# A change to a kernel

A Trainium2 kernel in Tile. Each change is traced through the code before it is run; then its result is given, and at the end why.

## The inputs

The reference program's inputs, by name, type and shape:

~~~text
L0_attn_x: float32 [4, 2048, 256]
L0_attn_Wqkv: float32 [768, 256]
L0_attn_bqkv: float32 [768]
L0_attn_Wpre: float32 [16, 16]
L0_attn_Wpost: float32 [16, 16]
L0_attn_Wout: float32 [256, 256]
L0_attn_bout: float32 [256]
L0_ffn_ln_gamma: float32 [256]
L0_ffn_ln_beta: float32 [256]
L0_ffn_mu: float32 [256, 16, 16]
L0_ffn_scale: float32 [1]
L0_ffn_w1: float32 [16, 256, 64]
L0_ffn_b1: float32 [16, 64]
L0_ffn_w2: float32 [16, 64, 256]
L0_ffn_b2: float32 [16, 256]
~~~

## The kernel

This version passes the check below.

~~~python
from contextlib import ExitStack
import numpy as np
import concourse.bass as bass
import concourse.tile as tile
from concourse import mybir
from concourse.bass import ts
from concourse.masks import make_identity
from concourse._compat import with_exitstack
F32 = mybir.dt.float32
AF = mybir.ActivationFunctionType
ALU = mybir.AluOpType
AX = mybir.AxisListType
P = 128
HEADS = 16
HEAD_DIM = 16
SCALE = HEAD_DIM ** -0.5
LN_EPS = 1e-5
NORM_EPS = 1e-12
@with_exitstack
def kernel_body(
    ctx: ExitStack,
    tc: tile.TileContext,
    x: bass.AP,
    wqkvT: bass.AP,
    bqkv: bass.AP,
    wpre: bass.AP,
    wpost: bass.AP,
    woutT: bass.AP,
    bout: bass.AP,
    gamma: bass.AP,
    beta: bass.AP,
    mu: bass.AP,
    scale: bass.AP,
    w1: bass.AP,
    b1: bass.AP,
    w2: bass.AP,
    b2: bass.AP,
    rope: bass.AP,
    out: bass.AP,
):
    nc = tc.nc
    B, N, D = x.shape
    NT = N // P
    KC = D // P
    HD = HEAD_DIM
    HH = HD // 2
    ES = mu.shape[1]
    E, _, H = w1.shape
    S = ES // E
    NP = E // 2
    HALF = N // 2
    IB = P // HEADS
    GI = 64
    HC = HEADS // KC
    ROWS = 12
    HP = HEADS // 2
    QN = N // 4
    NB = GI // IB
    HT = NT // 2
    IQ = IB // 2
    const = ctx.enter_context(tc.tile_pool(name="const", bufs=1))
    seq = ctx.enter_context(tc.tile_pool(name="seq", bufs=1))
    work = ctx.enter_context(tc.tile_pool(name="work", bufs=2))
    small = ctx.enter_context(tc.tile_pool(name="small", bufs=4))
    def row_const(ap, n, name):
        t = const.tile([P, n], F32, tag=name, name=name)
        nc.scalar.dma_start(t, ap.partition_broadcast(P))
        return t
    wmix_sb = const.tile([P, 2 * HEADS], F32, tag="wmix", name="wmix_sb")
    nc.gpsimd.memset(wmix_sb, 0.0)
    wpre_h = wpre.rearrange("(r a d) g -> a r d g", a=2, d=HD)
    for r in range(P // HP):
        i, h = divmod(r % 4, 2)
        nc.scalar.dma_start(
            wmix_sb[r * HP : (r + 1) * HP, i * HEADS : (i + 1) * HEADS], wpre_h[h, :, 0, :]
        )
    wblk_sb = const.tile([P, HEADS, IB], F32, tag="wblk", name="wblk_sb")
    nc.gpsimd.memset(wblk_sb, 0.0)
    for i in range(IB):
        nc.scalar.dma_start(
            wblk_sb[i * HEADS : (i + 1) * HEADS, :, i], wpost.rearrange("(h g) -> h g", g=HEADS)
        )
    wquad_sb = const.tile([P, HEADS, IQ], F32, tag="wquad", name="wquad_sb")
    nc.vector.tensor_add(wquad_sb, wblk_sb[:, :, :IQ], wblk_sb[:, :, IQ:])
    wout_sb = const.tile([P, KC, D], F32, tag="wout", name="wout_sb")
    nc.scalar.dma_start(wout_sb, woutT.rearrange("(c p) n -> p c n", p=P))
    bout_sb = row_const(bout, D, "bout_sb")
    scale_sb = row_const(scale, 1, "scale_sb")
    b1_sb = const.tile([P, NP], F32, tag="b1", name="b1_sb")
    nc.scalar.dma_start(b1_sb, b1)
    ident = const.tile([P, P], F32, tag="ident", name="ident")
    make_identity(nc, ident)
    eps_sb = const.tile([P, 1], F32, tag="eps", name="eps_sb")
    nc.gpsimd.memset(eps_sb, LN_EPS)
    nc.vector.tensor_scalar_mul(wmix_sb, wmix_sb, SCALE)
    odd4 = const.tile([P, 4], F32, tag="odd4", name="odd4")
    nc.gpsimd.memset(odd4, 1.0)
    nc.gpsimd.affine_select(
        out=odd4, in_=odd4, compare_op=ALU.is_ge, fill=0.0,
        base=-HD, pattern=[[-32, 4]], channel_multiplier=1,
    )
    nc.gpsimd.affine_select(
        out=odd4, in_=odd4, compare_op=ALU.is_ge, fill=0.0,
        base=31, pattern=[[32, 4]], channel_multiplier=-1,
    )
    odd1 = const.tile([P, 1], F32, tag="odd1", name="odd1")
    nc.vector.tensor_reduce(odd1, odd4, AX.X, ALU.max)
    hmask = const.tile([P, 2], F32, tag="hmask", name="hmask")
    nc.vector.tensor_scalar(hmask[:, 0:1], odd1, -1.0, 1.0, ALU.mult, ALU.add)
    nc.vector.tensor_copy(hmask[:, 1:2], odd1)
    odd = const.tile([P, KC, GI], mybir.dt.int32, tag="odd", name="odd")
    nc.vector.tensor_copy(odd, odd1.unsqueeze(2).to_broadcast([P, KC, GI]))
    psum = {}
    def carve(room, *shapes):
        at, parts = 0, []
        for shape in shapes:
            n = int(np.prod(shape))
            part = room[:, at : at + n]
            if len(shape) == 2:
                part = part.rearrange("p (a c) -> p a c", c=shape[1])
            elif len(shape) == 3:
                part = part.rearrange("p (a c d) -> p a c d", c=shape[1], d=shape[2])
            parts.append(part)
            at += n
        return parts
    def k2(shape, name):
        return work.tile(shape, F32, tag="rows", name=name, bufs=ROWS)
    def evac(i, dst, src):
        if i % 2 == 0:
            nc.vector.tensor_copy(dst, src)
        else:
            nc.scalar.copy(dst, src)
    def exp_rows(lhs, rhs, e, name):
        halves, m2 = [], small.tile([P, 2], F32, tag="m2", name=f"m2_{name}")
        for j in range(2):
            pl = psum["l"].tile([P, HALF], F32, tag="l", name=f"l_{name}_{j}")
            for c in range(KC):
                for n0 in range(0, HALF, 512):
                    n1 = min(n0 + 512, HALF)
                    nc.tensor.matmul(
                        pl[:, n0:n1],
                        lhs[:, c, :],
                        rhs[:, c, j * HALF + n0 : j * HALF + n1],
                        start=(c == 0),
                        stop=(c == KC - 1),
                    )
            nc.vector.tensor_reduce(m2[:, j : j + 1], pl, AX.X, ALU.max, negate=True)
            halves.append(pl)
        m = small.tile([P, 1], F32, tag="m", name=f"m_{name}")
        nc.vector.tensor_tensor(m, m2[:, 0:1], m2[:, 1:2], ALU.min)
        z2 = small.tile([P, 2], F32, tag="z2", name=f"z2_{name}")
        for j, pl in enumerate(halves):
            nc.scalar.activation(
                e[:, ts(j, HALF)], pl, AF.Exp, bias=m, accum_out=z2[:, j : j + 1]
            )
        rz = small.tile([P, 1], F32, tag="rz", name=f"rz_{name}")
        nc.vector.tensor_add(rz, z2[:, 0:1], z2[:, 1:2])
        nc.vector.reciprocal(rz, rz)
        return e, rz
    def times_rows(e, v, name):
        po = psum["t"].tile([P, 512], F32, tag="t", name=f"o_{name}")
        G = 4
        def turn(g):
            pt = psum["t"].tile([P, G, P], F32, tag="t", name=f"t_{name}_{g}")
            for k in range(G):
                nc.tensor.transpose(pt[:, k, :], e[:, ts(g * G + k, P)], ident)
            et = k2([P, G, P], f"et_{name}_{g}")
            evac(g, et, pt)
            return et
        et = turn(0)
        for g in range(NT // G):
            nxt = turn(g + 1) if (g + 1) * G < NT else None
            for k in range(G):
                t = g * G + k
                nc.tensor.matmul(
                    po[:, :D], et[:, k, :], v[:, t, :], start=(t == 0), stop=(t == NT - 1)
                )
            et = nxt
        return po
    def norm_stats(src, t, st):
        nc.vector.bn_stats(st[:, t, :], src)
    def norm_finish(st, name):
        mv = small.tile([P, NT, 2], F32, tag="mv", name=f"mv_{name}", bufs=2)
        for t in range(NT):
            nc.vector.bn_aggr(mv[:, t, :], st[:, t, :])
        rstd = small.tile([P, NT], F32, tag="rstd", name=f"rstd_{name}", bufs=2)
        nc.scalar.activation(rstd, mv[:, :, 1], AF.Sqrt, bias=eps_sb)
        nc.vector.reciprocal(rstd, rstd)
        return mv, rstd
    def norm_apply(dst, src, mv, rstd, t):
        nc.vector.tensor_scalar(
            dst, src, mv[:, t, 0:1], rstd[:, t : t + 1], ALU.subtract, ALU.mult
        )
    def new_stats(name):
        return small.tile([P, NT, 6], F32, tag="st", name=f"st_{name}", bufs=2)
    def load_x(b, t, xt):
        nc.sync.dma_start(xt, x[b, ts(t, P), :])
        return xt
    def qkv(b):
        room = work.tile([P, HT * HEADS * GI], F32, tag="aT0", name=f"wq_{b}", bufs=1)
        wqkv_sb, bqkv_sb, rope_sb = carve(room, [KC, 3 * D], [3 * D], [NT, 4 * HH])
        nc.scalar.dma_start(wqkv_sb, wqkvT.rearrange("(c p) n -> p c n", p=P))
        nc.scalar.dma_start(bqkv_sb, bqkv.partition_broadcast(P))
        nc.scalar.dma_start(rope_sb, rope.rearrange("(t p) k -> p t k", p=P))
        qT = seq.tile([P, NT, KC, P], F32, tag="qT", name=f"qT_{b}")
        kT = seq.tile([P, KC, N], F32, tag="kT", name=f"kT_{b}")
        v = seq.tile([P, NT, D], F32, tag="v", name=f"v_{b}")
        def project(t):
            xt = load_x(b, t, k2([P, D], f"x_{b}_{t}"))
            px = psum["t"].tile([P, 4, P], F32, tag="t", name=f"px_{b}_{t}")
            for c in range(KC):
                nc.tensor.transpose(px[:, c, :], xt[:, ts(c, P)], ident)
            xT = k2([P, KC, P], f"xT_{b}_{t}")
            nc.scalar.copy(xT, px[:, :KC, :])
            pqk = psum["t"].tile([P, 512], F32, tag="t", name=f"pqk_{b}_{t}")
            pv = psum["t"].tile([P, 512], F32, tag="t", name=f"pv_{b}_{t}")
            for c in range(KC):
                nc.tensor.matmul(
                    pqk[:, : 2 * D], xT[:, c, :], wqkv_sb[:, c, : 2 * D],
                    start=(c == 0), stop=(c == KC - 1),
                )
            for c in range(KC):
                nc.tensor.matmul(
                    pv[:, :D], xT[:, c, :], wqkv_sb[:, c, 2 * D :],
                    start=(c == 0), stop=(c == KC - 1),
                )
            qk = k2([P, 2 * HEADS, 2, HH], f"qk_{b}_{t}")
            nc.vector.tensor_add(
                qk.rearrange("p h a d -> p (h a d)"), pqk[:, : 2 * D], bqkv_sb[:, : 2 * D]
            )
            nc.vector.tensor_add(v[:, t, :], pv[:, :D], bqkv_sb[:, 2 * D :])
            cc = rope_sb[:, t, : 2 * HH].unsqueeze(1).to_broadcast([P, 2 * HEADS, 2 * HH])
            ss = [
                rope_sb[:, t, (2 + a) * HH : (3 + a) * HH].unsqueeze(1).to_broadcast([P, 2 * HEADS, HH])
                for a in range(2)
            ]
            r = k2([P, 2 * HEADS, 2, HH], f"r_{b}_{t}")
            s = k2([P, 2 * HEADS, 2, HH], f"s_{b}_{t}")
            nc.vector.tensor_mul(
                r.rearrange("p h a d -> p h (a d)"), qk.rearrange("p h a d -> p h (a d)"), cc
            )
            for a in range(2):
                nc.gpsimd.tensor_mul(s[:, :, a, :], qk[:, :, 1 - a, :], ss[a])
            nc.vector.tensor_add(r, r, s)
            return r.rearrange("p h a d -> p (h a d)")
        def turn(t, r):
            pr = psum["t"].tile([P, 4, P], F32, tag="t", name=f"pr_{b}_{t}")
            for c in range(2 * KC):
                nc.tensor.transpose(pr[:, c, :], r[:, ts(c, P)], ident)
            nc.vector.tensor_copy(qT[:, t], pr[:, :KC, :])
            nc.scalar.copy(kT[:, :, ts(t, P)], pr[:, KC:, :])
        r = project(0)
        for t in range(NT):
            nxt = project(t + 1) if t + 1 < NT else None
            turn(t, r)
            r = nxt
        return qT, kT, v
    def attention(b, y, qT, kT, v):
        keep = tc.keep_in_program_order
        def matmul(*args, **kw):
            keep(nc.tensor.matmul(*args, **kw))
        st = new_stats(f"a{b}")
        n_pairs = N // (2 * IB)
        state = {}
        raws = {}
        def pair_of_banks(name):
            return psum["a"].tile([P, 2 * 512], F32, tag="a", name=name)
        def pair_q(n):
            qb = work.tile([P, KC, 2, 4, 2, 2, 2], F32, tag="qb", name=f"qb_{b}_{n}", bufs=3)
            t, t0 = divmod(n * 2 * IB, P)
            for g in range(2):
                for x in range(2):
                    d = 2 * x + g
                    for s0, s1 in ((0, 4 - d), (4 - d, 4)):
                        if s0 == s1:
                            continue
                        i0 = t0 + x * IB + (s0 + d) % 4 * 2
                        i1 = i0 + (s1 - s0) * 2
                        shape = [P, KC, i1 - i0, 2]
                        nc.gpsimd.tensor_tensor(
                            qb[:, :, g, s0:s1, :, :, x].rearrange("p c s i h -> p c (s i) h"),
                            qT[:, t, :, i0:i1].unsqueeze(3).to_broadcast(shape),
                            hmask.unsqueeze(1).unsqueeze(1).to_broadcast(shape),
                            ALU.mult,
                        )
            return qb
        def raw_banks(n, c):
            if c == 0:
                raws[n] = {
                    "qb": pair_q(n),
                    "from": work.tile([P, HP, QN], F32, tag="raw", name=f"raw_{b}_{n}"),
                }
            qb = raws[n]["qb"]
            prs = []
            for r in range(4):
                if r % 2 == 0:
                    pr = pair_of_banks(f"s_{b}_{n}_{c}_{r}")
                prs.append(pr[:, ts(r % 2, QN)])
                rows = slice(32 * r, 32 * (r + 1))
                for q in range(4):
                    matmul(
                        prs[r][32 * q : 32 * (q + 1), :],
                        qb[rows, c, q % 2].rearrange("p s i h x -> p (s i h x)"),
                        kT[rows, c, ts(q, QN)],
                        start=True,
                        stop=True,
                    )
            raw = raws[n]["from"]
            return [lambda eng, r=r: eng(raw[:, 4 * c + r, :], prs[r]) for r in range(4)]
        def raw_rows(n):
            raw = raws[n]["from"]
            for j in range(2):
                raws[n][j] = [
                    work.tile([P, HALF], F32, tag="rows", name=f"rows_{b}_{n}_{j}_{x}", bufs=ROWS)
                    for x in range(2)
                ]
            for x in range(2):
                for q in range(2):
                    for j in range(2):
                        p0 = 32 * (2 * j + q)
                        keep(nc.sync.dma_start(raws[n][j][x][:, ts(q, QN)], raw[p0 + x : p0 + 32 : 2]))
        def logits(n, j):
            if j == 0:
                state[n] = {
                    "m2": small.tile([P, 2, 2], F32, tag="m2", name=f"m2_{b}_{n}"),
                    "z2": small.tile([P, 2, 2], F32, tag="z2", name=f"z2_{b}_{n}"),
                }
            s = state[n]
            pls = [pair_of_banks(f"l_{b}_{n}_{j}_{x}") for x in range(2)]
            for x in range(2):
                for h in range(2):
                    for q in range(4):
                        c = (q + 2 * x + h) % 4
                        matmul(
                            pls[x][32 * c : 32 * (c + 1), ts(h, 512)],
                            wmix_sb[32 * q : 32 * (q + 1), :],
                            raws[n][j][x][32 * q : 32 * (q + 1), ts(h, 512)],
                            start=True,
                            stop=True,
                        )
            s["l", j] = pls
            s["e", j] = raws[n][j]
            if j == 1:
                raws.pop(n)
        def top(n, j, x):
            s = state[n]
            keep(
                nc.vector.tensor_reduce(
                    s["m2"][:, x, j : j + 1], s["l", j][x], AX.X, ALU.max, negate=True
                )
            )
        def expo(n, j, x):
            s = state[n]
            keep(
                nc.scalar.activation(
                    s["e", j][x], s["l", j][x], AF.Exp,
                    bias=s["m2"][:, x, j : j + 1], accum_out=s["z2"][:, x, j : j + 1],
                )
            )
        def shares(n):
            s = state[n]
            m2 = s["m2"]
            m = small.tile([P, 2, 1], F32, tag="m", name=f"m_{b}_{n}")
            keep(nc.vector.tensor_tensor(m, m2[:, :, 0:1], m2[:, :, 1:2], ALU.min))
            f = small.tile([P, 2, 2], F32, tag="f", name=f"f_{b}_{n}")
            keep(nc.vector.tensor_tensor(f, m.to_broadcast([P, 2, 2]), m2, ALU.subtract))
            keep(nc.scalar.activation(f, f, AF.Exp))
            s["f"] = f
        def weights(n):
            s = state[n]
            f = s["f"]
            zf = small.tile([P, 2, 2], F32, tag="zf", name=f"zf_{b}_{n}")
            keep(nc.vector.tensor_tensor(zf, f, s["z2"], ALU.mult))
            z = small.tile([P, 2, 1], F32, tag="rz", name=f"z_{b}_{n}")
            keep(nc.vector.tensor_tensor(z, zf[:, :, 0:1], zf[:, :, 1:2], ALU.add))
            keep(nc.vector.reciprocal(z, z))
            keep(nc.vector.tensor_tensor(f, f, z.to_broadcast([P, 2, 2]), ALU.mult))
            s["w"] = []
            for x, blk in enumerate((wquad_sb, wblk_sb)):
                shape = [P, 2, blk.shape[1] * blk.shape[2]]
                w = work.tile(shape, F32, tag=f"w{x}", name=f"w{x}_{b}_{n}", bufs=2)
                nc.gpsimd.tensor_tensor(
                    w,
                    blk.rearrange("p g i -> p (g i)").unsqueeze(1).to_broadcast(shape),
                    f[:, x, :].unsqueeze(2).to_broadcast(shape),
                    ALU.mult,
                )
                s["w"].append(w)
        aT = {}
        def mix(n, j):
            s = state[n]
            grp, k = divmod(2 * n, NB)
            if k == 0:
                aT[grp, j] = work.tile(
                    [P, HT, HEADS, GI], F32, tag=f"aT{j}", name=f"aT_{b}_{grp}_{j}", bufs=1
                )
            at = aT[grp, j]
            e, w = s["e", j], [w[:, j, :] for w in s["w"]]
            pts = [pair_of_banks(f"t_{b}_{n}_{j}_{x}") for x in (1, 0)][::-1]
            def quads():
                for a in range(HT):
                    for r in range(2):
                        for c in range(2):
                            k0, o0 = a * P + 64 * c, r * 512 + a * HEADS * IQ
                            matmul(
                                pts[0][64 * c : 64 * (c + 1), o0 : o0 + HEADS * IQ],
                                e[0][64 * r : 64 * (r + 1), k0 : k0 + 64],
                                w[0][64 * r : 64 * (r + 1)],
                                start=True, stop=True,
                            )
            def full(a0, a1):
                for a in range(a0, a1):
                    matmul(pts[1][:, ts(a, P)], e[1][:, ts(a, P)], w[1], start=True, stop=True)
            def copy(eng, x, r):
                tiles, i0, ni = (
                    (slice(0, HT), k * IB + r * IQ, IQ) if x == 0 else (ts(r, HT // 2), (k + 1) * IB, IB)
                )
                dst = at[:, tiles, :, i0 : i0 + ni]
                src = pts[x][:, ts(r, 512)]
                eng(dst, src.rearrange("p (a g i) -> p a g i", a=dst.shape[1], g=HEADS))
            return quads, full, copy
        outT, xs, todo = {}, {}, []
        def values(grp, j):
            at = aT.pop((grp, j))
            po = pair_of_banks(f"o_{b}_{grp}_{j}").rearrange("p (f n) -> p f n", f=KC)
            po = po[:, :, : 2 * GI].rearrange("p f (a i) -> p f a i", a=2)
            def part(a0, a1):
                for a in range(a0, a1):
                    for hf in range(KC):
                        for c in range(4):
                            g0 = 2 * (4 * hf + c)
                            matmul(
                                po[32 * c : 32 * (c + 1), hf].rearrange("p a i -> p (a i)"),
                                v[:, j * HT + a, g0 * HD : (g0 + 2) * HD],
                                at[:, a, g0 : g0 + 2, :].rearrange("p a i -> p (a i)"),
                                start=(a == 0),
                                stop=(a == HT - 1),
                            )
            def copy():
                it, half = divmod(grp, P // GI)
                if half == 0 and j == 0:
                    outT[it] = work.tile([P, KC, P], F32, tag="ao", name=f"aoT_{b}_{it}", bufs=1)
                dst = outT[it][:, :, ts(half, GI)]
                own = dst
                if j == 1:
                    own = work.tile([P, KC, GI], F32, tag="ao1", name=f"ao1_{b}_{grp}", bufs=1)
                keep(nc.vector.tensor_copy(own, po[:, :, 0, :]))
                keep(nc.vector.copy_predicated(own, odd, po[:, :, 1, :]))
                if j == 1:
                    keep(nc.vector.tensor_add(dst, dst, own))
                    if half == P // GI - 1:
                        todo.append(it)
                elif half == P // GI - 1:
                    xt = work.tile([P, D], F32, tag="x", name=f"xr_{b}_{it}", bufs=1)
                    xs[it] = load_x(b, it, xt)
                    nc.gpsimd.tensor_add(xt, xt, bout_sb)
            return part, copy
        def finish(it):
            oT = outT.pop(it)
            pz = pair_of_banks(f"pz_{b}_{it}")
            for c in range(KC):
                matmul(
                    pz[:, :D], oT[:, c, :], wout_sb[:, c, :], start=(c == 0), stop=(c == KC - 1)
                )
            keep(nc.vector.tensor_add(y[:, it, :], pz[:, :D], xs.pop(it)))
            keep(nc.vector.bn_stats(st[:, it, :], y[:, it, :]))
        def V(dst, src):
            keep(nc.vector.tensor_copy(dst, src))
        def S_(dst, src):
            keep(nc.scalar.copy(dst, src))
        per = GI // (2 * IB)
        for n in range(2):
            for c in range(KC):
                for f, eng in zip(raw_banks(n, c), (V, S_, V, S_)):
                    f(eng)
            raw_rows(n)
        for n in range(n_pairs + 2):
            cur, nxt, prv = n < n_pairs, n + 2 < n_pairs, 0 < n <= n_pairs
            for j in range(2):
                raw = raw_banks(n + 2, j) if nxt else []
                if cur:
                    logits(n, j)
                while todo:
                    finish(todo.pop())
                grp, late = divmod(2 * n + j - 2 * per - 1, 2 * per)
                val = grp >= 0 and late < 2 and grp < N // GI
                quads, full, t_copy = mix(n - 1, j) if prv else [lambda *args: None] * 3
                part, o_copy = values(grp, late) if val else [lambda *args: None] * 2
                full(0, HT // 2)
                part(0, HT // 2)
                if val:
                    full(HT // 2, 3 * HT // 4)
                    part(HT // 2, HT)
                    full(3 * HT // 4, HT)
                    quads()
                else:
                    quads()
                    full(HT // 2, HT)
                for f, eng in zip(raw, (S_, S_, S_, V)):
                    f(eng)
                if cur:
                    top(n, j, 0)
                    expo(n, j, 0)
                    top(n, j, 1)
                    expo(n, j, 1)
                    if j == 1:
                        shares(n)
                t_copy(V, 1, 0)
                o_copy()
                t_copy(S_, 1, 1)
                t_copy(V, 0, 0)
                t_copy(S_, 0, 1)
                if j == 1:
                    if cur:
                        weights(n)
                    if nxt:
                        raw_rows(n + 2)
                    if prv:
                        state.pop(n - 1)
        while todo:
            finish(todo.pop())
        mv, rstd = norm_finish(st, f"a{b}")
        for t in range(NT):
            norm_apply(y[:, t, :], y[:, t, :], mv, rstd, t)
    def moe(b, y):
        room = work.tile([P, HT * HEADS * GI], F32, tag="aT0", name=f"wm_{b}", bufs=1)
        w1_sb, w2_sb, *es = carve(room, [KC, E, H], [NP, D], *[[N]] * (ES // P))
        for c in range(KC):
            nc.scalar.dma_start(
                w1_sb[:, c], w1[:, c * P : (c + 1) * P, :].rearrange("e p h -> p e h")
            )
        nc.scalar.dma_start(w2_sb, w2.rearrange("r k d -> k r d"))
        room = work.tile([P, HT * HEADS * GI], F32, tag="aT1", name=f"wn_{b}", bufs=1)
        gamma_sb, beta_sb, b2_sb, hd, mun, sq, ones, rmu = carve(
            room, [D], [D], [ES // P, D], [NP, 2 * S], [KC, ES], [KC, ES], [P], [ES]
        )
        nc.scalar.dma_start(gamma_sb, gamma.partition_broadcast(P))
        nc.scalar.dma_start(beta_sb, beta.partition_broadcast(P))
        nc.scalar.dma_start(b2_sb, b2.rearrange("(c p) d -> p c d", p=P))
        nc.gpsimd.memset(hd, 0.0)
        nc.gpsimd.memset(ones, 1.0)
        nc.scalar.dma_start(mun, mu.rearrange("(c p) e -> p c e", p=P))
        st = new_stats(f"m{b}")
        for t in range(NT):
            norm_stats(y[:, t, :], t, st)
        nc.gpsimd.tensor_mul(sq, mun, mun)
        pn = psum["t"].tile([P, 512], F32, tag="t", name=f"pn_{b}")
        for c in range(KC):
            nc.tensor.matmul(pn[:, :ES], ones, sq[:, c], start=(c == 0), stop=(c == KC - 1))
        nc.scalar.activation(rmu, pn[:, :ES], AF.Sqrt)
        nc.vector.tensor_scalar_max(rmu, rmu, NORM_EPS)
        nc.vector.reciprocal(rmu, rmu)
        for c in range(KC):
            nc.vector.tensor_mul(mun[:, c], mun[:, c], rmu)
        mv, rstd = norm_finish(st, f"m{b}")
        xn = seq.tile([P, NT, D], F32, tag="v", name=f"xn_{b}")
        ss = small.tile([P, NT], F32, tag="ss", name=f"ss_{b}", bufs=2)
        for t in range(NT):
            norm_apply(xn[:, t, :], y[:, t, :], mv, rstd, t)
            nc.gpsimd.tensor_mul(xn[:, t, :], xn[:, t, :], gamma_sb)
            nc.gpsimd.tensor_add(xn[:, t, :], xn[:, t, :], beta_sb)
            junk = k2([P, D], f"sq_{b}_{t}")
            nc.scalar.activation(junk, xn[:, t, :], AF.Square, accum_out=ss[:, t : t + 1])
        rn = small.tile([P, NT], F32, tag="rn", name=f"rn_{b}", bufs=2)
        nc.scalar.activation(rn, ss, AF.Sqrt)
        nc.vector.tensor_scalar_max(rn, rn, NORM_EPS)
        nc.vector.reciprocal(rn, rn)
        uT = seq.tile([P, KC, N], F32, tag="kT", name=f"uT_{b}")
        for t in range(NT):
            u = k2([P, D], f"u_{b}_{t}")
            nc.vector.tensor_scalar(
                u, xn[:, t, :], rn[:, t : t + 1], scale_sb, ALU.mult, ALU.mult
            )
            pu = psum["t"].tile([P, 4, P], F32, tag="t", name=f"pu_{b}_{t}")
            for c in range(KC):
                nc.tensor.transpose(pu[:, c, :], u[:, ts(c, P)], ident)
            evac(t, uT[:, :, ts(t, P)], pu[:, :KC, :])
        si = k2([P, ES // P, D], f"si_{b}")
        ers = [exp_rows(mun[:, :, ts(c, P)], uT, es[c], f"d{b}_{c}") for c in range(ES // P)]
        for c, (e, rz) in enumerate(ers):
            po = times_rows(e, xn, f"d{b}_{c}")
            nc.vector.tensor_scalar_mul(si[:, c, :], po[:, :D], rz)
        siT = k2([P, KC, ES], f"siT_{b}")
        for k in range(KC):
            pt = psum["t"].tile([P, 4, P], F32, tag="t", name=f"ps_{b}_{k}")
            for c in range(ES // P):
                nc.tensor.transpose(pt[:, c, :], si[:, c, ts(k, P)], ident)
            evac(k, siT[:, k, :].rearrange("p (c q) -> p c q", q=P), pt[:, : ES // P, :])
        ph = psum["t"].tile([P, 512], F32, tag="t", name=f"ph_{b}")
        for r in range(NP):
            for k in range(KC):
                nc.tensor.matmul(
                    ph[:, ts(r, 2 * S)],
                    w1_sb[:, k, 2 * r : 2 * r + 2, :].rearrange("p e h -> p (e h)"),
                    siT[:, k, ts(r, 2 * S)],
                    start=(k == 0),
                    stop=(k == KC - 1),
                )
        hb = k2([P, NP, 2 * S], f"hb_{b}")
        nc.vector.tensor_add(
            hb,
            ph[:, : NP * 2 * S].rearrange("p (r s) -> p r s", s=2 * S),
            b1_sb.unsqueeze(2).to_broadcast([P, NP, 2 * S]),
        )
        for a in range(2):
            nc.scalar.activation(
                hd[a * H : (a + 1) * H, :, ts(a, S)], hb[a * H : (a + 1) * H, :, ts(a, S)], AF.Gelu
            )
        per = P // (2 * S)
        pso = psum["t"].tile([P, ES // P, D], F32, tag="t", name=f"pso_{b}")
        for r in range(NP):
            a = (r % per) * 2 * S
            nc.tensor.matmul(
                pso[a : a + 2 * S, r // per, :], hd[:, r, :], w2_sb[:, r, :], start=True, stop=True
            )
        so = k2([P, ES // P, D], f"so_{b}")
        nc.vector.tensor_add(so, pso, b2_sb)
        st = new_stats(f"f{b}")
        def slot_weights(t):
            pl = psum["t"].tile([P, 512], F32, tag="t", name=f"pc_{b}_{t}")
            for c in range(KC):
                nc.tensor.matmul(
                    pl[:, :ES], uT[:, c, ts(t, P)], mun[:, c, :], start=(c == 0), stop=(c == KC - 1)
                )
            m = small.tile([P, 1], F32, tag="m", name=f"mc_{b}_{t}")
            nc.vector.tensor_reduce(m, pl[:, :ES], AX.X, ALU.max, negate=True)
            ce = k2([P, ES], f"ce_{b}_{t}")
            z = small.tile([P, 1], F32, tag="zc", name=f"zc_{b}_{t}")
            nc.scalar.activation(ce, pl[:, :ES], AF.Exp, bias=m, accum_out=z)
            rz = small.tile([P, 1], F32, tag="rzc", name=f"rzc_{b}_{t}")
            nc.vector.reciprocal(rz, z)
            return ce, rz
        def combine(t, ce, rz):
            pt = psum["t"].tile([P, 4, P], F32, tag="t", name=f"pct_{b}_{t}")
            for c in range(ES // P):
                nc.tensor.transpose(pt[:, c, :], ce[:, ts(c, P)], ident)
            cT = k2([P, ES // P, P], f"cT_{b}_{t}")
            evac(t, cT, pt[:, : ES // P, :])
            po = psum["t"].tile([P, 512], F32, tag="t", name=f"pf_{b}_{t}")
            for c in range(ES // P):
                nc.tensor.matmul(
                    po[:, :D], cT[:, c, :], so[:, c, :], start=(c == 0), stop=(c == ES // P - 1)
                )
            nc.vector.scalar_tensor_tensor(
                y[:, t, :], po[:, :D], rz, y[:, t, :], ALU.mult, ALU.add
            )
            norm_stats(y[:, t, :], t, st)
        cr = slot_weights(0)
        for t in range(NT):
            nxt = slot_weights(t + 1) if t + 1 < NT else None
            combine(t, *cr)
            cr = nxt
        mv, rstd = norm_finish(st, f"f{b}")
        for t in range(NT):
            norm_apply(y[:, t, :], y[:, t, :], mv, rstd, t)
        q = max(NT // 4, 1)
        for i in range(0, NT, q):
            nc.sync.dma_start(
                out[b, i * P : (i + q) * P, :].rearrange("(t p) d -> p t d", p=P),
                y[:, i : i + q, :],
            )
    def stage_psum(**bufs):
        stack = ExitStack()
        for name, n in bufs.items():
            psum[name] = stack.enter_context(
                tc.tile_pool(name=f"ps_{name}", bufs=n, space=bass.MemoryType.PSUM)
            )
        return stack
    for b in range(B):
        with stage_psum(t=8):
            heads = qkv(b)
        y = heads[0].rearrange("p t c i -> p t (c i)")
        with stage_psum(a=4):
            attention(b, y, *heads)
        with stage_psum(l=2, t=4):
            moe(b, y)
def _rope_table(n):
    inv = np.float32(1.0) / np.float32(10000.0) ** (
        np.arange(0, HEAD_DIM, 2, dtype=np.float32) / np.float32(HEAD_DIM)
    )
    f = (np.arange(n, dtype=np.float32)[:, None] * inv[None, :].astype(np.float32)).astype(np.float64)
    c, s = np.cos(f), np.sin(f)
    return np.concatenate([c, c, -s, s], axis=1).astype(np.float32)
def kernel(**inputs):
    import concourse.bacc as _bacc
    from concourse.bass_utils import run_bass_kernel_spmd as _run
    a = {k: np.asarray(v) for k, v in inputs.items()}
    x = a["L0_attn_x"]
    E, D, H = a["L0_ffn_w1"].shape
    S = a["L0_ffn_mu"].shape[2]
    ins = {
        "x": x,
        "wqkvT": a["L0_attn_Wqkv"].T,
        "bqkv": a["L0_attn_bqkv"],
        "wpre": np.repeat(a["L0_attn_Wpre"].T, HEAD_DIM, axis=0),
        "wpost": a["L0_attn_Wpost"].T.reshape(-1),
        "woutT": a["L0_attn_Wout"].T,
        "bout": a["L0_attn_bout"],
        "gamma": a["L0_ffn_ln_gamma"],
        "beta": a["L0_ffn_ln_beta"],
        "mu": a["L0_ffn_mu"].reshape(D, E * S),
        "scale": a["L0_ffn_scale"],
        "w1": a["L0_ffn_w1"],
        "b1": a["L0_ffn_b1"].reshape(E // 2, 2 * H).T,
        "w2": a["L0_ffn_w2"].reshape(E // 2, 2 * H, D),
        "b2": np.repeat(a["L0_ffn_b2"], S, axis=0),
        "rope": _rope_table(x.shape[1]),
    }
    nc = _bacc.Bacc("TRN2", target_bir_lowering=False, num_devices=1)
    arrays, args = {}, []
    for name, v in ins.items():
        v = np.ascontiguousarray(v)
        arrays[f"in_{name}_dram"] = v
        args.append(
            nc.dram_tensor(f"in_{name}_dram", v.shape, mybir.dt.from_np(v.dtype), kind="ExternalInput").ap()
        )
    args.append(nc.dram_tensor("out_0_dram", x.shape, F32, kind="ExternalOutput").ap())
    with tile.TileContext(nc) as tc:
        kernel_body(tc, *args)
    r = _run(nc, [arrays], core_ids=[0])
    return r.results[0]["out_0_dram"]
~~~

## The check

Each version is built for the chip and then run in the instruction-level simulator with its race detector on. The run must end, and the outputs must be finite and agree with the reference within bounds. A version can fail by a data race, a semaphore race, a deadlock, NaN or inf, wrong values, a read of memory that it has not written, or a refusal by the build. The simulator fills memory that was never written with NaN and refuses most reads of bytes that still belong to an earlier tile. Tile gives a tile its slot at its first write; tiles of one tag take their slots in the order in which the code first writes them, while other ready work may be reordered; a deadlock over slots is found when the kernel is built.

## Change 1, to the kernel above

~~~diff
--- before.py
+++ after.py
@@ -291,22 +291,22 @@
                     "from": work.tile([P, HP, QN], F32, tag="raw", name=f"raw_{b}_{n}"),
                 }
             qb = raws[n]["qb"]
-            prs = []
+            prs = [pair_of_banks(f"s_{b}_{n}_{c}_{u}") for u in range(2)]
             for r in range(4):
-                if r % 2 == 0:
-                    pr = pair_of_banks(f"s_{b}_{n}_{c}_{r}")
-                prs.append(pr[:, ts(r % 2, QN)])
                 rows = slice(32 * r, 32 * (r + 1))
                 for q in range(4):
                     matmul(
-                        prs[r][32 * q : 32 * (q + 1), :],
+                        prs[r // 2][32 * q : 32 * (q + 1), ts(r % 2, QN)],
                         qb[rows, c, q % 2].rearrange("p s i h x -> p (s i h x)"),
                         kT[rows, c, ts(q, QN)],
                         start=True,
                         stop=True,
                     )
             raw = raws[n]["from"]
-            return [lambda eng, r=r: eng(raw[:, 4 * c + r, :], prs[r]) for r in range(4)]
+            def copy(eng, u):
+                r = 4 * c + 2 * u
+                eng(raw[:, r : r + 2, :].rearrange("p r k -> p (r k)"), prs[u])
+            return copy
         def raw_rows(n):
             raw = raws[n]["from"]
             for j in range(2):
@@ -375,8 +375,8 @@
             keep(nc.vector.tensor_tensor(z, zf[:, :, 0:1], zf[:, :, 1:2], ALU.add))
             keep(nc.vector.reciprocal(z, z))
             keep(nc.vector.tensor_tensor(f, f, z.to_broadcast([P, 2, 2]), ALU.mult))
-            s["w"] = []
-            for x, blk in enumerate((wquad_sb, wblk_sb)):
+            s["w"] = {}
+            for x, blk in ((1, wblk_sb), (0, wquad_sb)):
                 shape = [P, 2, blk.shape[1] * blk.shape[2]]
                 w = work.tile(shape, F32, tag=f"w{x}", name=f"w{x}_{b}_{n}", bufs=2)
                 nc.gpsimd.tensor_tensor(
@@ -385,7 +385,7 @@
                     f[:, x, :].unsqueeze(2).to_broadcast(shape),
                     ALU.mult,
                 )
-                s["w"].append(w)
+                s["w"][x] = w
         aT = {}
         def mix(n, j):
             s = state[n]
@@ -395,47 +395,49 @@
                     [P, HT, HEADS, GI], F32, tag=f"aT{j}", name=f"aT_{b}_{grp}_{j}", bufs=1
                 )
             at = aT[grp, j]
-            e, w = s["e", j], [w[:, j, :] for w in s["w"]]
+            e, w = s["e", j], {x: w[:, j, :] for x, w in s["w"].items()}
             pts = [pair_of_banks(f"t_{b}_{n}_{j}_{x}") for x in (1, 0)][::-1]
-            def quads():
-                for a in range(HT):
-                    for r in range(2):
-                        for c in range(2):
-                            k0, o0 = a * P + 64 * c, r * 512 + a * HEADS * IQ
-                            matmul(
-                                pts[0][64 * c : 64 * (c + 1), o0 : o0 + HEADS * IQ],
-                                e[0][64 * r : 64 * (r + 1), k0 : k0 + 64],
-                                w[0][64 * r : 64 * (r + 1)],
-                                start=True, stop=True,
-                            )
-            def full(a0, a1):
-                for a in range(a0, a1):
-                    matmul(pts[1][:, ts(a, P)], e[1][:, ts(a, P)], w[1], start=True, stop=True)
-            def copy(eng, x, r):
-                tiles, i0, ni = (
-                    (slice(0, HT), k * IB + r * IQ, IQ) if x == 0 else (ts(r, HT // 2), (k + 1) * IB, IB)
-                )
-                dst = at[:, tiles, :, i0 : i0 + ni]
-                src = pts[x][:, ts(r, 512)]
-                eng(dst, src.rearrange("p (a g i) -> p a g i", a=dst.shape[1], g=HEADS))
-            return quads, full, copy
+            for a in range(HT):
+                matmul(pts[1][:, ts(a, P)], e[1][:, ts(a, P)], w[1], start=True, stop=True)
+            for a in range(HT):
+                for r in range(2):
+                    for c in range(2):
+                        k0, o0 = a * P + 64 * c, r * 512 + a * HEADS * IQ
+                        matmul(
+                            pts[0][64 * c : 64 * (c + 1), o0 : o0 + HEADS * IQ],
+                            e[0][64 * r : 64 * (r + 1), k0 : k0 + 64],
+                            w[0][64 * r : 64 * (r + 1)],
+                            start=True, stop=True,
+                        )
+            def copy(eng, x):
+                dst = at[:, :, :, (k + x) * IB : (k + x + 1) * IB]
+                if x == 0:
+                    eng(
+                        dst.rearrange("p a g (r i) -> p r (a g) i", i=IQ),
+                        pts[0].rearrange("p (r t i) -> p r t i", r=2, i=IQ),
+                    )
+                else:
+                    eng(
+                        dst.rearrange("p a g i -> p (a g) i"),
+                        pts[1].rearrange("p (t i) -> p t i", i=IB),
+                    )
+            return copy
         outT, xs, todo = {}, {}, []
         def values(grp, j):
             at = aT.pop((grp, j))
             po = pair_of_banks(f"o_{b}_{grp}_{j}").rearrange("p (f n) -> p f n", f=KC)
             po = po[:, :, : 2 * GI].rearrange("p f (a i) -> p f a i", a=2)
-            def part(a0, a1):
-                for a in range(a0, a1):
-                    for hf in range(KC):
-                        for c in range(4):
-                            g0 = 2 * (4 * hf + c)
-                            matmul(
-                                po[32 * c : 32 * (c + 1), hf].rearrange("p a i -> p (a i)"),
-                                v[:, j * HT + a, g0 * HD : (g0 + 2) * HD],
-                                at[:, a, g0 : g0 + 2, :].rearrange("p a i -> p (a i)"),
-                                start=(a == 0),
-                                stop=(a == HT - 1),
-                            )
+            for a in range(HT):
+                for hf in range(KC):
+                    for c in range(4):
+                        g0 = 2 * (4 * hf + c)
+                        matmul(
+                            po[32 * c : 32 * (c + 1), hf].rearrange("p a i -> p (a i)"),
+                            v[:, j * HT + a, g0 * HD : (g0 + 2) * HD],
+                            at[:, a, g0 : g0 + 2, :].rearrange("p a i -> p (a i)"),
+                            start=(a == 0),
+                            stop=(a == HT - 1),
+                        )
             def copy():
                 it, half = divmod(grp, P // GI)
                 if half == 0 and j == 0:
@@ -454,7 +456,7 @@
                     xt = work.tile([P, D], F32, tag="x", name=f"xr_{b}_{it}", bufs=1)
                     xs[it] = load_x(b, it, xt)
                     nc.gpsimd.tensor_add(xt, xt, bout_sb)
-            return part, copy
+            return copy
         def finish(it):
             oT = outT.pop(it)
             pz = pair_of_banks(f"pz_{b}_{it}")
@@ -469,35 +471,27 @@
         def S_(dst, src):
             keep(nc.scalar.copy(dst, src))
         per = GI // (2 * IB)
+        none = lambda *args: None
         for n in range(2):
             for c in range(KC):
-                for f, eng in zip(raw_banks(n, c), (V, S_, V, S_)):
-                    f(eng)
+                raw_copy = raw_banks(n, c)
+                raw_copy(S_, 0)
+                raw_copy(V, 1)
             raw_rows(n)
         for n in range(n_pairs + 2):
             cur, nxt, prv = n < n_pairs, n + 2 < n_pairs, 0 < n <= n_pairs
             for j in range(2):
-                raw = raw_banks(n + 2, j) if nxt else []
+                raw_copy = raw_banks(n + 2, j) if nxt else none
                 if cur:
                     logits(n, j)
+                t_copy = mix(n - 1, j) if prv else none
                 while todo:
                     finish(todo.pop())
                 grp, late = divmod(2 * n + j - 2 * per - 1, 2 * per)
                 val = grp >= 0 and late < 2 and grp < N // GI
-                quads, full, t_copy = mix(n - 1, j) if prv else [lambda *args: None] * 3
-                part, o_copy = values(grp, late) if val else [lambda *args: None] * 2
-                full(0, HT // 2)
-                part(0, HT // 2)
-                if val:
-                    full(HT // 2, 3 * HT // 4)
-                    part(HT // 2, HT)
-                    full(3 * HT // 4, HT)
-                    quads()
-                else:
-                    quads()
-                    full(HT // 2, HT)
-                for f, eng in zip(raw, (S_, S_, S_, V)):
-                    f(eng)
+                o_copy = values(grp, late) if val else none
+                raw_copy(S_, 0)
+                raw_copy(V, 1)
                 if cur:
                     top(n, j, 0)
                     expo(n, j, 0)
@@ -505,14 +499,12 @@
                     expo(n, j, 1)
                     if j == 1:
                         shares(n)
-                t_copy(V, 1, 0)
+                t_copy(V, 1)
+                t_copy(S_, 0)
+                if cur and j == 1:
+                    weights(n)
                 o_copy()
-                t_copy(S_, 1, 1)
-                t_copy(V, 0, 0)
-                t_copy(S_, 0, 1)
                 if j == 1:
-                    if cur:
-                        weights(n)
                     if nxt:
                         raw_rows(n + 2)
                     if prv:
~~~

### Trace

1. The hunks, in order.
- `raw_banks`: both `s_` tiles are taken as `prs`. The return value is one `copy(eng, u)` that moves a whole 1024-column PSUM tile (tag "a") into two rows of `raw`.
- `weights`: `s["w"]` becomes a dict, and x=1 is built before x=0 (tags w1, w0).
- `mix`: the matmuls are traced inside the call, `t` x=1 then `t` x=0. `copy(eng, x)` moves a whole tile into `aT`.
- `values`: the matmuls are traced inside the call, and it returns `copy` alone.
- Prologue: raw copies become S_ for u=0 and V for u=1.
- Main loop: `mix(n - 1, j)` moves ahead of the `finish` loop, `values` follows `finish`, and the raw copies are S_ 0 and V 1. `t_copy` is V for x=1 and S_ for x=0. `weights` moves before `o_copy`.

2. Sizes. `ts(h, 512)` for h=0,1 on a row of HALF columns gives HALF=1024, N=2048, QN=512, NT=16, HT=8. `n_pairs` = 2048/16 = 128. GI=64 and IB=8 give per=4. A tile of tag "a" is [128, 1024] fp32 = 4 KiB, two banks. `stage_psum(a=4)` therefore fills all 8 banks with 4 slots.

3. Are the indices of `raw_banks` right? Old tile r//2, half r%2 went to `raw[:, 4c + r, :]`. New r = 4c+2u covers rows 4c+2u and 4c+2u+1, with source columns 0:512 and 512:1024. Rows of `raw` are contiguous at QN, so `(r k)` merges. `prs[r // 2][..., ts(r % 2, QN)]` keeps each matmul in one bank. The values are unchanged.

4. Is the `t` x=0 copy the same mapping? Quads write column r*512 + a*64 + g*4 + i. The source view `(r t i)` with t = a*16+g gives r*512 + t*4 + i, which agrees. In the destination, a has step 1024 and g has step 64, and 16*64 = 1024, so `(a g)` merges. The shape is [128, 2, 128, 4] on both sides. For x=1, the source is a*128 + g*8 + i = t*8 + i, and the destination columns are (k+1)*8 to (k+2)*8, as before. VectorE and ScalarE may both read PSUM and write SBUF. This closes.

5. Does the dict break a reader of `s["w"]`? `mix` reads it with `.items()` and uses w[0], w[1]. `weights(n-1)` ran one trip earlier at j=1. Each w tag has 2 buffers, and the writer for n only waits on readers of n-2, whose `mix` ended in trip n-1. This closes.

6. Slots in the prologue. Each `raw_banks` takes two of four slots, freed by S_ 0 and V 1. No cycle arises.

7. Slots in an ordinary trip, for example n=4, j=0. The PE order kept by `matmul` is s0, s1, l0, l1, t1, t0. The first four fill the pool. t1 needs s0 freed, by `raw_copy(S_, 0)`, the first ACT instruction of the trip. t0 needs s1 freed by `raw_copy(V, 1)`, the first DVE instruction of the trip when `finish` does not run. Of this trip's work both copies depend only on the s matmuls, already ahead on PE. This closes.

8. Slots in a trip with `values`, for example n=9, j=0: 18-9 = 9 gives grp=1, late=1. After t0 comes o, which needs l0: `top(n, j, 0)` on DVE and `expo(n, j, 0)` on ACT. Neither waits on o, since `o_copy()` is traced after them. `weights` before `o_copy` needs f and z2 from ACT, traced earlier. The sequence closes.

9. When does `finish` first run? `todo.append(it)` needs j==1 (late=1) and half==1, so grp=1: that is the `o_copy` of n=9, j=0. The next trip, n=9, j=1, finds `todo` = [0]. There cur is true (9<128), nxt is true (11<128) and prv is true.

10. Trace n=9, j=1 on each engine.
- PE: s0, s1 from `raw_banks(11, 1)`; l0, l1 from `logits(9, 1)`; t1, t0 from `mix(8, 1)`; then pz from `finish(0)`.
- DVE: `keep(nc.vector.tensor_add(y[:, it, :], pz[:, :D], ...))`, the kept `bn_stats`, then `raw_copy(V, 1)`, then `top(9, 1, 0)`.
- ACT: `raw_copy(S_, 0)`, then `expo`, which waits on `top`'s m2.

11. Can t0 obtain a slot there? All tiles of trip (9,0) are released by copies, `top` and `expo` earlier in the order, so the pool holds s0, s1, l0, l1. t1 takes s0's slot after the ACT copy. t0 needs one of s1, l0, l1, or t1's slot. s1 waits for `raw_copy(V, 1)`; l0 and l1 wait for `top`; t1 waits for `t_copy(V, 1)`. All four are DVE instructions that stand behind the `tensor_add` that reads pz. That add needs the pz matmul, which stands behind t0's matmuls on PE through `keep`. The circle is: t0 matmul, DVE copy of s1, DVE add of pz, pz matmul, t0 matmul.

12. Could reordering open the circle? `matmul`, `finish`'s add, `V` and `top` all pass through `keep = tc.keep_in_program_order`, whose name and use fix the order on each engine. Tags also take slots in code order, so pz cannot be first written before t0. Even if pz came to its slot, it would be the sixth tile since s0 and would need a second release, which DVE holds back too.

13. Did the earlier order have the circle? There PE ran s0, s1, l0, l1, pz, t1. pz took s0's slot, freed by the two ACT copies r=0,1 with no DVE step, so the add could finish before the V copy. Moving `mix` ahead of `finish` gave that one DVE-free slot to t1. The difference is explained by the moved line `t_copy = mix(n - 1, j) if prv else none`.

14. Remaining place: is the write of y[:, 0] a hazard against `pair_q`? `pair_q(11)` reads t = 176//128 = 1, so block 0 of qT is no longer read. This closes.

15. Weighing: mappings and operands hold. The only fault is the slot cycle at n=9, j=1, met on every schedule that honours the kept order. The forecast is a deadlock over the "a" slots, found at the build.

Verdict before the run: it deadlocks (chance of passing: 4 in 100).

### Result

The version deadlocked.

~~~text
DeadlockException: Deadlock detected!
Tile xr_0_1_4688 (needed by I-4689, InstDMACopy from kernel.py::197) is waiting for a slot of tag 'x' of pool 'work' (bufs=1); all of that tag's slots are held by xr_0_0_2723.
Tile qb_0_15_3722 (needed by I-3723, InstTensorTensor from kernel.py::280) is waiting for a slot of tag 'qb' of pool 'work' (bufs=3); all of that tag's slots are held by qb_0_12_3024, qb_0_13_3234, qb_0_14_3444.
Tile t_0_8_1_0_2943 (needed by I-2952, InstMatmult from kernel.py::261) is waiting for a slot of tag 'a' of pool 'ps_a' (bufs=4); all of that tag's slots are held by l_0_9_1_0_2923, l_0_9_1_1_2924, s_0_11_1_1_2906, t_0_8_1_1_2942.
If the tiles on a line above must be live at the same time, raise bufs= for their tag or give some of them another tag.
  line 710, in kernel: with tile.TileContext(nc) as tc:
~~~

## Trying a fix

Step 11 found this fault: `t_0_8_1_0_2943` waits while `l_0_9_1_0_2923`, `l_0_9_1_1_2924`, `s_0_11_1_1_2906` and `t_0_8_1_1_2942` hold all four "a" slots. The repair must trace `finish` before `mix`, so `pz` gets the slot that ScalarE frees; the merged copies stay.

~~~diff
--- before.py
+++ after.py
@@ -485,7 +485,7 @@
                 if cur:
                     logits(n, j)
-                t_copy = mix(n - 1, j) if prv else none
                 while todo:
                     finish(todo.pop())
+                t_copy = mix(n - 1, j) if prv else none
                 grp, late = divmod(2 * n + j - 2 * per - 1, 2 * per)
                 val = grp >= 0 and late < 2 and grp < N // GI
~~~

At n=9, j=1, `pz` follows l1 and takes s0's slot after `raw_copy(S_, 0)`. The add then runs, `raw_copy(V, 1)` follows, and t1 and t0 use the slots of `pz` and s1. Trips with `finish` have no `values`, so five tiles do not become six with `o`. The slot count is unchanged. The remaining risk is a fault in the merged copies or in the earlier `weights` that the deadlock hid; passing is the likelier outcome. Chance of passing: 88 in 100.

The patched version passed the check.

The run confirms the circle and its cure; the patched version was not run on a chip. Given up: `mix` ahead of `finish`. "five tiles do not become six" is false: at n=9, j=1 such a trip first writes seven, and `o` would be the eighth. By the slot count, deferring the `pz` add past `raw_copy(V, 1)` and `top(n, j, 0)` would also do, though it was not run; "must trace" in the try is therefore too strong.

## Why change 1 failed

The rule that decides is this: no slot release may stand, on its own engine, behind a read of a tile whose first write waits for that release. It rests on the per-engine order that `keep` asks for in the code and on the first-write slot order stated in the check. Before the change, `finish` preceded `mix`, so the read of its tile never stood in front of a release that the tile's first write waits for.

On a chip. The build stops while the instructions are being ordered, so no program exists and nothing reaches a chip.

The trace in hindsight. Steps 9 to 11 decided it, and the run of change 1 bears them out.

Step 12's count, "it would be the sixth tile since s0 and would need a second release", holds only for pz put ahead of t0, which the same step rules out: in code order s0, s1, l0, l1, t1, t0, pz make pz the seventh tile, needing a third release. The circle does not depend on it.

Step 12 also took the effect of `keep_in_program_order` from its name and use, since its body is not printed; the deadlock bears this out.

The patched version keeps the mappings of steps 3 and 4 and passed, which settles those for the check.

To carry over. When a block that allocates tiles is moved past another under kept per-engine order, list the tiles of each tag in first-write order for each combination of optional blocks that a trip can run, and check that no slot release stands, on its own engine, behind a read of a tile whose first write waits, directly or through an earlier first write, for that release. A release behind a read of a later tile is safe when that tile gets its slot and all its writes without it, as s1's release behind the read of `pz` is in the first kernel.
